# A change to a kernel

A Trainium2 kernel in raw Bass. Each change is traced through the code before it is run; then its result is given, and at the end why.

## The inputs

From the reference program:

~~~python
kernel_name = 'mk_perceiver_d1_seqx_r2_e9bed4'
~~~

The reference program's inputs, by name, type and shape:

~~~text
x: float32 [4, 128, 512]
ctx_1024: float32 [4, 2048, 512]
L0_xattn_Wq: float32 [512, 1024]
L0_xattn_bq: float32 [1024]
L0_xattn_Wk: float32 [512, 1024]
L0_xattn_bk: float32 [1024]
L0_xattn_Wv: float32 [512, 1024]
L0_xattn_bv: float32 [1024]
L0_xattn_Wo: float32 [1024, 512]
L0_xattn_bo: float32 [512]
L0_attn_head_mask: float32 [16]
L0_attn_qkv_w: float32 [1536, 512]
L0_attn_qkv_b: float32 [1536]
L0_attn_fc_w: float32 [512, 512]
L0_attn_fc_b: float32 [512]
L0_ffn_sim_matrix: float32 [512, 16]
L0_ffn_gates: float32 [16]
L0_ffn_q_proj: float32 [16, 512, 128]
L0_ffn_k_proj: float32 [16, 512, 128]
L0_ffn_v_proj: float32 [16, 512, 128]
L0_ffn_o_proj: float32 [16, 128, 512]
~~~

## The kernel

This version passes the check below. Parts that the changes do not touch are left out, as marked.

~~~python
import math
from collections import deque, namedtuple
from contextlib import ExitStack
import concourse.bass as bass
from concourse import mybir
F32 = mybir.dt.float32
F32R = mybir.dt.float32r
I32 = mybir.dt.int32
ALU = mybir.AluOpType
ACT = mybir.ActivationFunctionType
AX = mybir.AxisListType
P = 128
BANK = 512
# ... lines 14 to 17 left out
        self.NB, self.TQ, self.D = x.shape
        self.S = ctx.shape[1] * P
        self.C = self.D // P
# ... lines 21 to 23 left out
        self.NP = self.H // 2
        self.SB = self.S // BANK
        self.NC = self.S // P
        self.HALF = self.NP // 2
LN_STEPS = ("stats_done", "mv_done", "var_done", "std_done", "rstd_done", "xn_done")
def make_identity(nc, pool, ident, sem):
    nc.gpsimd.memset(ident[:], 0.0).then_inc(sem, 1)
    pool.wait_ge(sem, 1)
    nc.gpsimd.affine_select(out=ident[:], in_=ident[:], compare_op=ALU.not_equal, fill=1.0, base=0,
                            pattern=[[-1, P]], channel_multiplier=1).then_inc(sem, 1)
class Shared:
    def __init__(self, ctx, nc, Z):
        sb = lambda name, shape, dt=F32: ctx.enter_context(nc.sbuf_tensor(name, shape, dt))
        self.ident = sb("ident", [P, P])
# ... lines 38 to 51 left out
NEG = -3e38
NORM_EPS = 1e-12
EG = 4
# ... lines 55 to 62 stand in the diff
y01 y10 sp32 sp33 y11 sw3 al3 wt3 sf3 y20 hl2 hl3 wl3 sh2 gn1 sh3 y21 gl1 gt1 y30 wt4 gc1 y31 y02 wl4 y03 y12 y13 y22 y23 y32
wt5 wl5 y33 wl6 wt6"""
def items_of(names):
    items = []
    for name in names.split():
        kind = name.rstrip("0123456789")
        number = name[len(kind):]
# ... lines 70 to 93 stand in the diff
            self.products[t] = items_of(names) + self.products[t] if t == self.LAST else self.products[t] + items_of(names)
        self.outs = [x for t in self.products for x in self.products[t] if x[0] == "o"]
        self.rest = items_of(TAIL)
        self.rest += self.experts()
        self.first = []
# ... lines 99 to 105 stand in the diff
                return
            for y in [x[:2] + (r,) for r in range(4)] if x[0] == "sl" else [x]:
                place_one(y)
        ends = {"sx": "xl", "sw": "al", "sh": "hl"}
        at = {x: n for n, x in enumerate(self.rest)}
        at.update({x: at[ends[x[0]], x[1]] for x in self.rest if x[0] in ends})
        def place_one(x):
            if x in at:
                banks.remove(soonest := min(banks, key=lambda bank: at.get(last[bank], -1)))
                banks.appendleft(soonest)
            bank = banks.popleft()
            banks.append(bank)
            self.bank[x], self.earlier[x], last[bank] = bank, last.get(bank), x
            counts[x[0]] = counts.get(x[0], 0) + 1
            self.nth[x] = counts[x[0]]
# ... lines 121 to 132 stand in the diff
        for x in self.rest:
            place(x)
        units = [x for t in self.products for x in self.products[t] if x[0] == "sl"] + [x for x in self.rest if x[0] == "sl"]
        self.unit = {x[1:]: n for n, x in enumerate(units)}
        self.rank = {b: n for n, b in enumerate(SELF_ORDER)}
        self.y_last = {x[1]: self.nth[x] for x in self.rest if x[0] == "y"}
        outs = [x for x in self.rest if x[0] == "eo"]
        self.last_out = {x[2]: n for n, x in enumerate(outs)}
        self.same_rows = {x: [z for z in outs[:n] if z[2] == x[2]][-1] for n, x in enumerate(outs) if any(z[2] == x[2] for z in outs[:n])}
# ... lines 142 to 148 stand in the diff
        self.filled = {x: 16 * (n // STAGE_SLOTS + 1) for n, x in enumerate(self.staged)}
        self.weight_count, self.splits = {}, {t: [] for t in range(self.LAST + 1)}
        for t, x in work:
            if x[0] != "ctx":
                self.weight_count[x] = len(self.weight_count) + 1
            if t >= 0:
                self.splits[t].append(x)
        self.LAST_WEIGHT = len(self.weight_count)
        loads = [(work[max(n - STAGE_SLOTS, 0)][0], 0, n, x) for n, x in enumerate(self.staged)]
# ... lines 158 to 163 stand in the diff
        rest = []
        follow = {(4, 0): "wt7", (4, 1): "wl7", (5, 0): "wt8", (5, 1): "wl8", (6, 0): "wt9", (6, 1): "wl9", (7, 0): "wt10",
                  (7, 1): "wl10", (8, 0): "wt11", (8, 1): "wl11 eq0 eq1", (8, 3): "es", (9, 0): "wt12", (9, 1): "wl12 ee", (9, 3): "en",
# ... lines 167 to 176 left out
class Tail:
    KINDS = ("sx", "pq", "pk", "sq", "sk", "sv", "tq", "tk", "sl", "sp", "sw", "sf", "sh", "sim", "gl", "y", "eq", "es", "ep", "ea", "eo")
    def __init__(self, ctx, nc, Z, M, G, ps, W, unit_at, kst_at, wo_at, spare_at, attn_at, v_at):
        self.nc, self.Z, self.M, self.G, self.ps, self.W = nc, Z, M, G, ps, W
        NB, C, D, E = Z.NB, Z.C, Z.D, Z.E
        KB = 1024
        at = lambda name, shape, where, dt=F32: nc.alloc_sbuf_tensor_at("t_" + name, shape, dt, offset=where)
        sb = lambda name, shape, dt=F32: ctx.enter_context(nc.sbuf_tensor("t_" + name, shape, dt))
        sem = lambda name: ctx.enter_context(nc.semaphore("t_" + name))
        self.H, self.HD, self.R = 16, SELF_HD, P // SELF_HD
        H, HD, R = self.H, self.HD, self.R
        wk_at, stage_at = M.wv_at + 16 * KB, M.wv_at + 24 * KB
        self.xn = sb("xn", [P, D])
# ... lines 190 to 198 left out
        self.bias = at("bias", [P, 4, D], wk_at)
# ... lines 200 to 204 left out
        self.prob = ([at(f"prob{n}", [P, R, P], unit_at[1] + 2 * n * KB) for n in range(4)]
                     + [at("prob4", [P, R, P], kst_at + 2 * KB), at("prob5", [P, R, P], spare_at)])
# ... lines 207 to 222 left out
        self.mx, self.nmx = part("mx", [P, NB]), part("nmx", [P, NB])
# ... lines 224 to 247 left out
        self.steps = 0
# ... lines 249 to 262 left out
    def sync(self, sp, X, projections, fc_b, qkv_b, out):
        G, NB = self.G, self.Z.NB
        sp.wait_ge(X.k_psum, G.TOTAL)
        for n in range(3):
            sp.dma_start(self.bias[:, n], qkv_b[n:n + 1].broadcast_to([P, self.Z.D])).then_inc(self.bias_in, 16)
        sp.dma_start(self.bias[:, 3], fc_b.rearrange("(a d) -> a d", a=1).broadcast_to([P, self.Z.D])).then_inc(self.bias_in, 16)
        sp.wait_ge(X.pv_done, 2 * G.TOTAL)
# ... lines 270 to 283 left out
    def pool(self, pool, X, item, sim_matrix):
        nc, G, kind = self.nc, self.G, item[0]
        if kind == "const":
            pool.wait_ge(X.pv_done, 2 * G.TOTAL)
# ... lines 288 to 300 left out
    def tensor(self, pe, X, item, bank_free):
        nc, G, Z, kind = self.nc, self.G, self.Z, item[0]
        if kind not in self.KINDS:
            return
        C, R, HD, W, E = Z.C, self.R, self.HD, self.W, Z.E
        ident = self.M.ident
# ... lines 307 to 311 left out
        ps, nth = self.bank(item), G.nth[item]
        def passes(out, a, w, terms):
            for n, (i, j, c) in enumerate(terms):
                mm = nc.tensor.matmul(out, a(i, c), w(j, c), start=n == 0, stop=n == len(terms) - 1)
            return mm
        def turn(parts):
            for n, part in enumerate(parts):
                mm = nc.tensor.transpose(ps[:, n * P:(n + 1) * P], part, ident[:])
# ... lines 320 to 322 left out
        if kind == "sx":
            pe.wait_ge(self.xn_done, item[1] + 1)
            turn([cols(self.xn, c) for c in range(C)]).then_inc(self.psum[kind], 1)
# ... lines 326 to 346 left out
        elif kind == "sp":
            u = G.unit[item[1:]]
            pe.wait_ge(self.norm_done, u + 1)
            turn([self.prob[u % 6][:, g] for g in range(R)]).then_inc(self.psum[kind], 1)
        elif kind == "sw":
# ... lines 352 to 354 left out
            for g in range(R):
                for r in range(R):
                    mm = nc.tensor.matmul(ps[r * HD:(r + 1) * HD, g * P:(g + 1) * P], self.v[k % 2][:, R * g + r],
                                          self.pT[:, k % 2 * R + r, g], start=True, stop=True)
            mm.then_inc(self.psum[kind], 1)
# ... lines 360 to 367 left out
        elif kind == "sim":
            pe.wait_ge(self.const_done, 4)
            pe.wait_ge(self.sq_done, 1)
            for c in range(C):
                mm = nc.tensor.matmul(ps[:, :E], self.ones[:], self.sq[:, c], start=c == 0, stop=c == C - 1)
            mm.then_inc(self.psum[kind], 1)
        elif kind == "gl":
            pe.wait_ge(self.smlo_done, 1)
            for n, b in enumerate(G.group(item[1])):
                pe.wait_ge(self.out["sh"], G.rank[b] + 1)
                terms = [(hh, c) for hh in (self.hhi, self.hlo) for c in range(C)]
                for i, (hh, c) in enumerate(terms):
                    mm = nc.tensor.matmul(ps[:, n * 2 * E:(n + 1) * 2 * E], hh[:, b, c], self.sm_split[:, c],
                                          start=i == 0, stop=i == len(terms) - 1)
            mm.then_inc(self.psum[kind], 1)
        elif kind == "y":
# ... lines 384 to 388 left out
            for i, (hh, ww, c) in enumerate(terms):
                mm = nc.tensor.matmul(ps, hh[:, b, c], ww[:, c], start=i == 0, stop=i == len(terms) - 1)
            mm.then_inc(self.psum[kind], 1)
# ... lines 392 to 394 left out
        elif kind == "es":
            pe.wait_ge(self.out["eq"], 2)
            for b in range(Z.NB):
                mm = nc.tensor.matmul(ps[:, self.tokens(b)], self.eqT[:, 0, self.tokens(b)], self.eqT[:, 1, self.tokens(b)],
                                      start=True, stop=True)
            mm.then_inc(self.psum[kind], 1)
# ... lines 401 to 408 left out
        elif kind == "eo":
# ... lines 410 to 414 left out
            for i, (a, ww) in enumerate(terms):
                mm = nc.tensor.matmul(ps, self.eao[:, a, b], ww[:, e], start=i == 0, stop=i == 2)
            mm.then_inc(self.psum[kind], 1)
    def logits(self, pe, b, bank_free):
        G, R, HD = self.G, self.R, self.HD
# ... lines 420 to 427 left out
        for g in range(R):
            for r in range(R):
                rows = slice(r * HD, (r + 1) * HD)
                mm = self.nc.tensor.matmul(self.bank(("sl", b, r))[:, g * P:(g + 1) * P], self.qT[rows, b, g], self.kT[rows, b, g],
                                           start=True, stop=True)
                if g == R - 1:
                    mm.then_inc(self.psum["sl"], 1)
    def scalar(self, act, X, item):
        nc, G, Z, kind = self.nc, self.G, self.Z, item[0]
        C, R = Z.C, self.R
        nth = G.nth.get(item, 0)
        if kind == "sx":
            b = item[1]
            act.wait_ge(self.psum[kind], nth)
            if nth == 1:
                act.wait_ge(X.v_psum, Z.NC * G.HALVES)
            nc.scalar.copy(self.xT[:, 0, :, self.tokens(b)], self.bank(item).rearrange("p (c t) -> p c t", c=C)).then_inc(self.xhi_done, 1)
        elif kind in ("pq", "pk"):
            g, m = item[1], ("pq", "pk").index(kind)
            if nth == 1:
                act.wait_ge(self.hm_done, 3)
                act.wait_ge(X.pv_done, 4 * (G.TOTAL // 2 - (4, 3)[m]))
                act.wait_ge(X.sum_done, 3 * (G.TOTAL // 4 - 2))
# ... lines 451 to 466 left out
        elif kind == "sl":
# ... lines 468 to 473 left out
            for g in range(R):
                ins = nc.scalar.activation(self.prob[u % 6][:, g], self.bank(item)[:, g * P:(g + 1) * P], ACT.Exp,
                                           bias=self.negm[:, u % 4, g:g + 1], accum_out=self.sums[:, u % 4, g:g + 1])
# ... lines 477 to 515 left out
        elif kind == "ea":
            act.wait_ge(self.psum[kind], nth)
            nc.scalar.copy(self.eao[:, 0, item[1]], self.bank(item)[:, :P]).then_inc(self.eaohi_done, 1)
    def step(self, dve, ins):
        self.steps += 1
        ins.then_inc(self.chain, 1)
        dve.wait_ge(self.chain, self.steps)
# ... lines 523 to 536 left out
    def wide_root(self, dve, x, y):
        V, E = self.nc.vector, x.shape[-1]
# ... lines 539 to 544 left out
    def vector(self, dve, X, item):
        nc, G, Z, M, kind = self.nc, self.G, self.Z, self.M, item[0]
        V, C, R, E, NB = nc.vector, Z.C, self.R, Z.E, Z.NB
        nth = G.nth.get(item, 0)
        stats, mv = M.stats[:].rearrange("p (b s) -> p b s", b=NB), M.mv[:].rearrange("p (b s) -> p b s", b=NB)
        if kind == "ln":
# ... lines 551 to 559 left out
            V.tensor_scalar(self.xn[:], X.xs[:, b], mv[:, b, 0:1], self.rstd[:, b:b + 1], ALU.subtract, ALU.mult).then_inc(self.xn_done, 1)
        elif kind == "lr":
            rows = slice(0, NB - 1)
            if item[1] == 0:
                dve.wait_ge(X.stats_done, rows.stop)
# ... lines 565 to 575 left out
        elif kind in ("sq", "sk"):
# ... lines 577 to 582 left out
            V.tensor_tensor((self.qn, self.kn)[m][:], self.bank(item), self.bias[:, m], ALU.add).then_inc(self.out[kind], 1)
        elif kind == "xf":
# ... lines 585 to 587 left out
            V.tensor_tensor(X.xs[:, b], X.xs[:, b], self.bias[:, 3], ALU.add).then_inc(self.fb_done, 1)
        elif kind == "sv":
# ... lines 590 to 596 left out
            V.tensor_tensor(self.v[(nth - 1) % 2][:], self.bank(item).rearrange("p (h d) -> p h d", h=self.H),
                            self.bias[:, 2].rearrange("p (h d) -> p h d", h=self.H), ALU.add).then_inc(self.out[kind], 1)
# ... lines 599 to 681 left out
        elif kind == "es":
# ... lines 683 to 687 left out
            V.tensor_scalar(self.nmx[:], self.mx[:], -P ** -0.5, None, ALU.mult).then_inc(self.emax_done, NB)
# ... lines 689 to 731 left out
    def gating(self, dve, item):
        V, E = self.nc.vector, self.Z.E
# ... lines 734 to 774 left out
        V, G, NB = self.nc.vector, self.G, self.Z.NB
# ... lines 776 to 782 left out
        ps, acc = self.bank(item), self.acc[t]
# ... lines 784 to 797 left out
def layer(nc, Z, M, x, ctx_in, Wq, bq, Wk, bk, Wv, bv, Wo, bo, q_s, self_w, qkv_b, fc_b, head_maskT, gates,
          sim_matrix, projections, out):
    NB, C, NP, S, SB, NC, D, HD, HALF, HW = Z.NB, Z.C, Z.NP, Z.S, Z.SB, Z.NC, Z.D, Z.HD, Z.HALF, Z.HW
    TOK = NB * P
    SCALE = HD ** -0.5
# ... lines 803 to 809 stand in the diff
    SCALED = range(3 * NC // 4, NC)
    with ExitStack() as ctx:
        sb = lambda name, shape, dt=F32: ctx.enter_context(nc.sbuf_tensor("b_" + name, shape, dt))
        at = lambda name, shape, where, dt=F32: nc.alloc_sbuf_tensor_at("b_" + name, shape, dt, offset=where)
        sem = lambda name: ctx.enter_context(nc.semaphore("b_" + name))
        ps = ctx.enter_context(nc.psum_tensor("b_ps", [P, 8, BANK], F32))
        wk, wv, ident = M.wk, M.wv, M.ident
# ... lines 817 to 819 left out
        V = sb("V", [P, NC, BANK])
        kst_at = nc.sbuf_base
        kst = sb("kst", [P, 2, BANK])
        q = sb("q", [P, 2, P])
        prob_at = nc.sbuf_base
        prob = sb("prob", [P, UNITS, 2, UC, P])
        unit_at = [prob_at + 8 * UC * P * n for n in range(UNITS)]
# ... lines 827 to 829 left out
        mx, sm = sb("mx", [P, 2, SB, P]), sb("sm", [P, 2, SB, P])
        attn_at = nc.sbuf_base
        attnT = sb("attnT", [P, NP, P])
        bqT, bkT, bvT = sb("bqT", [P, NP]), sb("bkT", [P, NP]), sb("bvT", [P, NP])
# ... lines 834 to 841 left out
        xn = at("xn", [P, NB, D], prob_at + 4 * C * HW)
        xhi = at("xhi", [P, C, TOK], prob_at + 4 * C * HW + 4 * NB * D, F32R)
        xlo = at("xlo", [P, NB, D], prob_at + 4 * C * HW, F32R)
        wq_parts = at("wq_parts", [P, 2, 2, C, P], unit_at[4], F32R)
# ... lines 846 to 849 left out
        q_out = at("q_out", [P, QBUFS, TOK], spare_at)
# ... lines 851 to 859 left out
        q_psum, q_done, ones_ready = sem("q_psum"), sem("q_done"), sem("ones_ready")
# ... lines 861 to 864 left out
        k_psum, k_out = sem("k_psum"), sem("k_out")
        s_psum, s_out = sem("s_psum"), sem("s_out")
        v_psum, v_out, o_psum, o_out = sem("v_psum"), sem("v_out"), sem("o_psum"), sem("o_out")
        top_done, mx_done, turn_psum, m_done = sem("top_done"), sem("mx_done"), sem("turn_psum"), sem("m_done")
        max_half, sum_half = sem("max_half"), sem("sum_half")
        spread_psum, sub_done, exp_done = sem("spread_psum"), sem("sub_done"), sem("exp_done")
        sum_done, total_done, pv_done = sem("sum_done"), sem("total_done"), sem("pv_done")
# ... lines 872 to 902 left out
        def _(sp):
# ... lines 904 to 911 left out
            def load_q(i):
                b, j = divmod(i, NP)
                if b == 0:
                    sp.wait_ge(q_stored[j % QBUFS], 16 * (j // QBUFS + 1))
                if i >= 2:
                    sp.wait_ge(s_psum, 2 * SB * (i - 1))
# ... lines 918 to 931 left out
            sp.dma_start(bkT[:], bk.rearrange("(j p) -> p j", p=P), allow_slow_non_contiguous=True).then_inc(bias_in, 16)
# ... lines 933 to 948 left out
        def _(pool):
            pool.dma_start(bqT[:], bq.rearrange("(j p) -> p j", p=P), allow_slow_non_contiguous=True).then_inc(bq_in, 16)
            pool.dma_start(bo_b[:], bo.rearrange("(a d) -> a d", a=1).broadcast_to([P, D])).then_inc(bo_in, 16)
            make_identity(nc, pool, ident, id_ready)
            nc.gpsimd.memset(ones[:], 1.0).then_inc(ones_ready, 1)
            tail.pool_begin(pool, head_maskT, qkv_b, gates)
            def chunk_rest(b, n):
                pool.wait_ge(chi_done, NC * b + n + 1)
                raw_chunk = M.stage[:, G.slot["ctx", b, n]].rearrange("p (c t) -> p c t", c=C)
                nc.gpsimd.tensor_tensor(ctxT[:, 1, :, n * P:(n + 1) * P], raw_chunk,
                                        ctxT[:, 0, :, n * P:(n + 1) * P].bitcast(F32), ALU.subtract).then_inc(clo_pool, 1)
            def mask_rows(item):
# ... lines 961 to 964 left out
                rows = M.stage[:, slot].rearrange("p (c t) -> p c t", c=C)
                nc.gpsimd.tensor_tensor(rows, rows, tail.hmT[:, :, None].broadcast_to([P, C, P]), ALU.mult).then_inc(scaled_done, 1)
            chunk_rest(0, 1)
            chunk_rest(0, 3)
            for j in range(NP):
                if 2 * j + 5 < NC:
                    chunk_rest(0, 2 * j + 5)
                pool.wait_ge(q_done, j + 1)
                pool.dma_start(q_s[j], q_out[:, j % QBUFS]).then_inc(q_stored[j % QBUFS], 16)
            pool.wait_ge(bo_in, 16)
# ... lines 975 to 982 stand in the diff
                        if item[2] not in LO_BY_DVE[item[1]]:
                            chunk_rest(item[1], item[2])
                    else:
# ... lines 986 to 992 stand in the diff
            for item in G.rest:
                tail.pool(pool, X, item, sim_matrix)
        @block.tensor
        def _(pe):
            def bank_free(item):
# ... lines 998 to 1001 left out
                if kind == "k":
                    pe.wait_ge(k_out, old[1] + 1)
                elif kind == "v":
                    pe.wait_ge(v_out, NC * old[1] + old[2] + 1)
                elif kind == "o":
                    pe.wait_ge(o_out, G.outs.index(old) + 1)
                elif kind == "s":
                    pe.wait_ge(s_out, TOTAL)
                    pe.wait_ge(top_done, (SB - 1) * NB * NP)
                elif kind == "m":
                    pe.wait_ge(sub_done, 2 * NB * NP)
                elif kind == "a":
                    pe.wait_ge(o_free, NB * NP)
                else:
                    pe.wait_ge(tail.out[kind], G.nth[old] * (EG if kind == "y" else 1))
            def value_chunk(item):
# ... lines 1018 to 1024 left out
                for m, (a, w, k) in enumerate(terms):
                    mm = nc.tensor.matmul(ps[:, G.bank[item]], ctxT[:, a, k, n * P:(n + 1) * P], wv[:, w, k],
                                          start=m == 0, stop=m == len(terms) - 1)
                mm.then_inc(v_psum, 1)
            def out_product(item):
                _, b, first, last = item
                bank_free(item)
                pe.wait_ge(wo_in, 16 * (2 * b + first // HALF + 1))
                pe.wait_ge(attn_done, NP * b + last)
                for i in range(first, last):
                    mm = nc.tensor.matmul(ps[:, G.bank[item]], attnT[:, i], wo[:, i % HALF], start=i == first, stop=i == last - 1)
                mm.then_inc(o_psum, 1)
            def keys(t):
                b, s, i = t // STEPS, t % SB, t // SB
                bank_free(("k", t))
                if t % STEPS < SB:
                    chunk_lo(pe, b, SB * s + SB - 1)
                if s == 0:
                    weight_lo(pe, ("wk", i))
                terms = [(a, w, k) for a, w in ((0, 0), (1, 0), (0, 1)) for k in range(C)]
                for m, (a, w, k) in enumerate(terms):
                    mm = nc.tensor.matmul(ps[:, G.bank["k", t]], wk[:, i % 2, w, k], ctxT[:, a, k, s * BANK:(s + 1) * BANK],
                                          start=m == 0, stop=m == len(terms) - 1)
                mm.then_inc(k_psum, 1)
            def scores(t):
                i = t // SB
# ... lines 1051 to 1063 stand in the diff
            def turn_top(i):
                pe.wait_ge(mx_done, i + 1)
                pe.wait_ge(sub_done, 2 * i)
                for h in range(2):
                    mm = nc.tensor.transpose(ps[:, MB, h * P:(h + 1) * P], mx[:, h, 0], ident[:])
                mm.then_inc(turn_psum, 1)
            def spread_top(i):
                pe.wait_ge(m_done, i + 1)
                for h in range(2):
                    mm = nc.tensor.matmul(ps[:, MB, (2 + h) * P:(3 + h) * P], tops[:, i % 2, h:h + 1].broadcast_to([P, P]), ident[:],
                                          start=True, stop=True)
                mm.then_inc(spread_psum, 1)
            def weigh(w):
                i, s = divmod(w, SB)
                pe.wait_ge(exp_done, w // 2 + 1)
                for half in range(2):
                    if s == 0 and half == 0 and i > 0:
                        pe.wait_ge(o_free, i)
                    if i < SUMMED and s == SB - 1 and half == 1:
                        pe.wait_ge(total_done, i + 1)
                        for h in range(2):
                            nc.tensor.matmul(ps[h * HD:(h + 1) * HD, OB, P:2 * P], ones[:], total[:, h],
                                             start=False, stop=True, skip_group_check=True)
                    pe.wait_ge(v_out, NC * (i // HALF) + 4 * s + 2 * half + 2)
                    for k in range(4):
                        c, h = 4 * s + 2 * half + k // 2, k % 2
                        col = (i % HALF * 2 + h) * HD
                        rows, weights = slice(h * HD, (h + 1) * HD), prob[:, w // 2 % UNITS, h, c % UC]
                        mm = nc.tensor.matmul(ps[rows, OB, 0:P], V[:, c, col:col + HD], weights, start=c == 0, stop=c == NC - 1)
                        if i >= SUMMED:
                            mm = nc.tensor.matmul(ps[rows, OB, P:2 * P], ones[:], weights, start=False, stop=c == NC - 1,
                                                  skip_group_check=True)
                    mm.then_inc(pv_done, 1)
            pe.wait_ge(id_ready, 2)
            pe.wait_ge(ones_ready, 1)
            for item in G.first:
                if item[0] == "v":
                    value_chunk(item)
                elif item[0] == "x":
# ... lines 1103 to 1109 stand in the diff
                    if j == 0:
                        pe.wait_ge(xT_done, NB)
                    pe.wait_ge(wq_lo, j + 1)
                    if j >= 2:
# ... lines 1114 to 1137 stand in the diff
                        out_product(item)
                    else:
                        tail.tensor(pe, X, item, bank_free)
# ... lines 1141 to 1143 left out
        def _(act):
            def split_hi(item):
                slot = G.slot[item]
                act.wait_ge(filled[slot], G.filled[item])
                if item[0] == "ctx":
# ... lines 1149 to 1151 left out
                    if b > 0:
                        act.wait_ge(k_psum, STEPS * b - SB + n // SB + 1)
                        act.wait_ge(v_psum, NC * (2 * b - 1) + n + 1)
                    nc.scalar.copy(ctxT[:, 0, :, n * P:(n + 1) * P], M.stage[:, slot].rearrange("p (c t) -> p c t", c=C)
                                   ).then_inc(chi_done, 1)
                    return
                if item[0] == "wk":
                    act.wait_ge(k_psum, SB * (item[1] - 1))
                else:
                    act.wait_ge(v_psum, NC * item[1])
                source, hi, _ = weight_parts(Z, M, item, M.stage[:, slot])
                nc.scalar.copy(hi, source).then_inc(whi_done, 1)
            def pre_split(n):
                act.wait_ge(pre_in[n], 16)
                source, hi, _ = weight_parts(Z, M, PRE[n], raw[n])
                nc.scalar.copy(hi, source).then_inc(pre_hi, 1)
            def query_weight(j):
# ... lines 1169 to 1171 left out
                if j >= 2:
                    act.wait_ge(q_psum, j - 1)
                nc.scalar.copy(wq_parts[:, j % 2, 0], wq[:, :, j * P:(j + 1) * P]).then_inc(wq_hi, 1)
            for n in range(C):
                pre_split(n)
            for n in range(3):
                split_hi(("ctx", 0, n))
            act.wait_ge(ln[2], 1)
            nc.scalar.activation(std[:], var[:], ACT.Sqrt).then_inc(ln[3], 1)
            split_hi(("ctx", 0, 3))
            act.wait_ge(bq_in, 16)
            for item in G.first:
# ... lines 1184 to 1190 stand in the diff
                    for n in range(C, len(PRE)):
                        pre_split(n)
                    for n in (6, 7):
                        split_hi(("ctx", 0, n))
                elif item[0] == "v" and item[2] + 4 < NC and item[2] not in (2, 3):
                    split_hi(("ctx", 0, item[2] + 4))
                elif item[0] == "q":
                    j = item[1]
# ... lines 1199 to 1235 stand in the diff
        @block.vector
        def _(dve):
            def chunk_rest(b, n):
                dve.wait_ge(chi_done, NC * b + n + 1)
                raw_chunk = M.stage[:, G.slot["ctx", b, n]].rearrange("p (c t) -> p c t", c=C)
# ... lines 1241 to 1246 left out
            def query_rest(j):
                dve.wait_ge(wq_hi, j + 1)
                nc.vector.tensor_tensor(wq_parts[:, j % 2, 1], wq[:, :, j * P:(j + 1) * P], wq_parts[:, j % 2, 0].bitcast(F32),
                                        ALU.subtract).then_inc(wq_lo, 1)
            def value_out(item):
                _, h, n = item
                dve.wait_ge(v_psum, NC * h + n + 1)
                if h > 0:
                    dve.wait_ge(pv_done, (HALF * h - 1) * ROUNDS + n // 2 + 1)
                nc.vector.tensor_copy(V[:, n], ps[:, G.bank[item]]).then_inc(v_out, 1)
            def residual(item):
                _, b, first, last = item
# ... lines 1259 to 1283 left out
            for b in range(NB):
                nc.vector.tensor_scalar(xn[:, b], xs[:, b], mv[:, b, 0:1], rstd[:, b:b + 1],
                                        ALU.subtract, ALU.mult).then_inc(ln[5], 1)
            dve.wait_ge(bq_in, 16)
            for item in G.first:
                if item[0] == "v":
                    value_out(item)
                    if item[2] + 4 < NC and item[2] % 2 == 0 and item[2] != 2:
                        chunk_rest(0, item[2] + 4)
# ... lines 1293 to 1299 stand in the diff
                    for n in range(C, len(PRE)):
                        pre_rest(n)
                    chunk_rest(0, 6)
                else:
                    j = item[1]
                    if j + 2 < NP:
                        query_rest(j + 2)
            pairs, summed = range(NB * NP), range(SUMMED)
            blocks = lambda unit, s: prob[:, unit % UNITS, :, s * SB:(s + 1) * SB]
            def max_step(i, s):
                dve.wait_ge(s_out, SB * i + s + 1)
                if i == 0 and s == 1:
                    for n in range(QBUFS):
# ... lines 1313 to 1320 stand in the diff
                nc.vector.tensor_tensor(mx[:, :, :2], mx[:, :, :2], mx[:, :, 2:], ALU.max).then_inc(max_half, 1)
                dve.wait_ge(max_half, i + 1)
                nc.vector.tensor_tensor(mx[:, :, 0], mx[:, :, 0], mx[:, :, 1], ALU.max).then_inc(mx_done, 1)
            def max_rows(i):
                dve.wait_ge(turn_psum, i + 1)
                nc.vector.tensor_reduce(tops[:, i % 2], ps[:, MB, :2 * P].rearrange("p (h t) -> p h t", h=2), AX.X, ALU.max
                                        ).then_inc(m_done, 1)
            def below_max(i, a):
                dve.wait_ge(spread_psum, i + 1)
                p = prob[:, (2 * i + a) % UNITS]
                top = ps[:, MB, 2 * P:].rearrange("p (h t) -> p h t", h=2)[:, :, None].broadcast_to([P, 2, UC, P])
                nc.vector.tensor_tensor(p, p, top, ALU.subtract).then_inc(sub_done, 1)
            def sum_step(i, s):
                dve.wait_ge(exp_done, 2 * i + s // 2 + 1)
                if s > 1:
                    dve.wait_ge(sum_done, (SB - 1) * i + s - 1)
                elif i > 0:
                    dve.wait_ge(total_done, i)
                so_far = blocks(2 * i, 0) if s == 1 else sm[:]
                nc.vector.tensor_tensor(sm[:], blocks(2 * i + s // 2, s % 2), so_far, ALU.add).then_inc(sum_done, 1)
            def sum_end(i):
                dve.wait_ge(sum_done, (SB - 1) * (i + 1))
                nc.vector.tensor_tensor(sm[:, :, :2], sm[:, :, :2], sm[:, :, 2:], ALU.add).then_inc(sum_half, 1)
                dve.wait_ge(sum_half, i + 1)
                if i > 0:
                    dve.wait_ge(pv_done, ROUNDS * i)
                nc.vector.tensor_tensor(total[:], sm[:, :, 0], sm[:, :, 1], ALU.add).then_inc(total_done, 1)
            def attention_out(i):
                dve.wait_ge(pv_done, ROUNDS * (i + 1))
                if i > 0:
                    dve.wait_ge(attn_done, i)
                nc.vector.reciprocal(rb[:], ps[:, OB, P:2 * P]).then_inc(rb_done, 1)
                dve.wait_ge(rb_done, i + 1)
                nc.vector.tensor_tensor(scaled[:], ps[:, OB, 0:P], rb[:], ALU.mult).then_inc(o_free, 1)
                dve.wait_ge(o_free, i + 1)
                if i == 0:
                    dve.wait_ge(xbo_done, NB)
                if i >= NP and i % HALF == 0:
                    old = [n for n, x in enumerate(G.outs) if x[1] == i // NP - 1 and x[3] <= i % NP + HALF]
                    dve.wait_ge(o_psum, old[-1] + 1)
# ... lines 1361 to 1394 stand in the diff
                        residual(item)
                    else:
                        tail.vector(dve, X, item)
            for item in G.rest:
                tail.vector(dve, X, item)
def laid_out(inputs):
    import numpy as np
    a = {name: np.asarray(value) for name, value in inputs.items()}
    x, ctx = a["x"], a["ctx_1024"]
    NB, _, D = x.shape
    S, C = ctx.shape[1], D // P
    HW = a["L0_xattn_Wq"].shape[1]
    E = a["L0_ffn_gates"].shape[0]
# ... lines 1408 to 1410 left out
    out = {
        "x": x,
        "ctx": ctx.reshape(NB, S // P, P, C, P).transpose(0, 1, 4, 3, 2).reshape(NB, S // P, P, D),
# ... lines 1414 to 1427 left out
def perceiver_layer(nc, out, x, ctx, Wq, bq, Wk, bk, Wv, bv, Wo, bo, head_maskT, self_w, qkv_b, fc_b,
                    sim_matrix, gates, q_proj, k_proj, v_proj, o_proj):
    Z = Shapes(x, ctx, gates)
# ... lines 1431 to 1433 left out
    with ExitStack() as outer:
        M = Shared(outer, nc, Z)
# ... lines 1436 to 1449 left out
~~~

## The check

Each version is built for the chip and then run in the instruction-level simulator with its race detector on. The run must end, and the outputs must be finite and agree with the reference within bounds. A version can fail by a data race, a semaphore race, a deadlock, NaN or inf, wrong values, a read of memory that it has not written, or a refusal by the build. The simulator fills memory that was never written with NaN and refuses most reads of bytes that still belong to an earlier tile. The race detector takes semaphore waits and drains, with what follows from them, as order. Queue order serves between TensorE's matmuls and transposes, except in the row-tile case below; on another engine it does not order a compute instruction's write after an earlier compute instruction's read, whatever the distance. It also counts as data races, when nothing orders them, two engines on one PSUM bank and 32-partition quadrant, reads included; two matmuls from different row tiles of one tiling mode into one bank and quadrant; and two Pool instructions in which different Q7 cores both read or both write the same 16 partitions, the cores being counted from each operand's start partition. A wait on an engine's compute instruction covers its earlier compute instructions. Most reads of SBUF or PSUM bytes last written under another tensor's name are refused, padding included.

## Change 1, to the kernel above

~~~diff
--- before.py
+++ after.py
@@ -55,8 +55,8 @@
 Cross = namedtuple("Cross", "xs k_psum pv_done v_psum sum_done stats_done chunk_lo")
 NO_BANK = ("ln", "lr", "gate", "xf", "xl", "al", "hl", "wl", "gn", "gt", "gc", "const", "cs", "sr", "wt", "ee", "en")
 TAIL_STEPS = {116: "lr0 lr1", 117: "lr2 lr3", 122: "lr4 ln0", 123: "sx0 xl0", 124: "ln1", 125: "ln2 sx1 gate xl1",
-              127: "sx2 xl2", 128: "pq0 pq1", 129: "pq2", 130: "pq3", 132: "pk0 pk1", 133: "pk2", 134: "pk3", 136: "const",
-              137: "sv0"}
+              127: "sx2 xl2", 128: "pq0 pq1", 129: "pq2", 130: "pq3", 132: "pk0 pk1", 133: "pk2", 134: "pk3", 134: "const",
+              135: "sv0"}
 TAIL = """sl00 sl01 sr00 sl02 xf0 sr01 sv1 sr02 sx3 xl3 sp00 sp01 sl03 sl10 xf1 xf2 sl11 sr03 sr10 sp02 sk3 sl12 sp03 sq3 cs tq3 xf3 tk3
 sw0 al0 sl13 sr11 sp10 sr12 wl0 wt0 sf0 sp11 sv2 sl20 sl21 sr13 sr20 sh0 sp12 sp13 sp20 sw1 al1 sl22 sl23 sr21 sr22 sv3 sf1 sp21
 wt1 wl1 sr23 sl30 hl0 sp22 sp23 sl31 sim hl1 sh1 sw2 sr30 al2 gn0 wl2 wt2 sl32 sl33 gl0 gt0 sr31 gc0 sf2 sp30 y00 sr32 sp31 sr33
@@ -70,24 +70,25 @@
         items.append((kind, int(number)) if kind in ("wt", "wl") else (kind,) + tuple(int(d) for d in number))
     return items
 class Plan:
-    LAG_WEIGH, RING = 8, 4
+    LAG_WEIGH, RING, SCORE_BANKS = 4, 2, (2, 3, 4, 5)
     def __init__(self, Z):
         NB, NC, NP, SB, C = Z.NB, Z.NC, Z.NP, Z.SB, Z.C
         self.STEPS = NP * SB
         self.TOTAL = NB * self.STEPS
-        self.LAST = self.TOTAL + 9
+        self.LAST = self.TOTAL + 7
+        self.ROUNDS = (self.LAST + 1) // 2
         self.HALVES = 2 * NB
         half = self.STEPS // 2
         self.products = {t: [] for t in range(self.LAST + 1)}
         for h in range(1, self.HALVES):
             for n in range(NC):
-                self.products[half * h + 7 + n // SB].append(("v", h, n))
+                self.products[half * h + 4 + 2 * (n // 6)].append(("v", h, n))
         self.outs = []
         for b in range(NB):
             at = b * self.STEPS
             groups = [(at + 27, 0, 4), (at + 42, 4, 8)]
             if b == NB - 1:
-                groups = [(at + 27, 0, 4), (at + 34, 4, 6), (at + 38, 6, 7), (at + 41, 7, 8)]
+                groups = [(at + 27, 0, 4), (at + 33, 4, 6), (at + 35, 6, 7), (at + 39, 7, 8)]
             for t, first, last in groups:
                 self.products[t].append(("o", b, first, last))
         for t, names in TAIL_STEPS.items():
@@ -99,7 +100,7 @@
         for item in "v0 v1 v2 v3 x v4 v5 q0 v6 q1 v7 v8 q2 v9 q3 v10 v11 q4 v12 q5 v13 v14 q6 v15 q7".split():
             self.first.append(("v", 0, int(item[1:])) if item[0] == "v" else ("q", int(item[1:])) if item[0] == "q" else ("x",))
         ring = [x for x in self.first if x[0] == "v"]
-        banks, last = deque(range(self.RING)), {}
+        banks, last = deque(range(4)), {}
         self.bank, self.earlier, self.nth, self.unit, counts = {}, {}, {}, {}, {}
         def place(x):
             if x[0] in NO_BANK or x in self.bank:
@@ -121,12 +122,13 @@
         for x in self.first:
             if x[0] == "v":
                 place(x)
-        for t in range(self.LAST + 1):
-            if t == self.TOTAL:
-                for bank in (4, 5):
+        banks = deque(range(self.RING))
+        for r in range(self.ROUNDS):
+            if 2 * r == self.TOTAL:
+                for bank in self.SCORE_BANKS:
                     banks.append(bank)
                     last[bank] = ("s", self.TOTAL - 1)
-            for x in [("k", t)] * (t < self.TOTAL) + self.products[t]:
+            for x in [("k", t) for t in (2 * r, 2 * r + 1) if t < self.TOTAL] + self.items(r):
                 place(x)
         banks.extend((6, 7))
         last.update({6: ("m",), 7: ("a",)})
@@ -142,7 +144,7 @@
         work = [(2 - self.STEPS, ("ctx", 0, n)) for n in range(NC)]
         work += [(SB * i - 3, ("wk", i)) for i in range(2, NB * NP)]
         work += [(half * h - 6 + c, ("wv", h, c)) for h in range(1, self.HALVES) for c in range(C)]
-        work += [(self.STEPS * b - (4 if b < NB else 3) + n // 2 - n // 6, ("ctx", b, n)) for b in range(1, NB + 1) for n in range(NC)]
+        work += [(self.STEPS * b - 4 + n // 2 - n // 6, ("ctx", b, n)) for b in range(1, NB + 1) for n in range(NC)]
         work.sort(key=lambda w: (w[0], ("ctx", "wk", "wv").index(w[1][0]), w[1]))
         self.staged = [x for _, x in work]
         self.slot = {x: n % STAGE_SLOTS for n, x in enumerate(self.staged)}
@@ -158,6 +160,8 @@
         loads += [(SB * i - 3, 1, i, ("q", i)) for i in range(2, NB * NP)]
         loads += [(half * k + (9 if k % 2 == 0 else 10), 2, k, ("wo", k)) for k in range(1, 2 * NB)]
         self.loads = [x for *_, x in sorted(loads[NC:])]
+    def items(self, r):
+        return self.products[2 * r] + self.products[2 * r + 1]
     def group(self, n):
         return SELF_ORDER[2 * n:2 * n + 2]
     def experts(self):
@@ -803,7 +807,7 @@
     ROUNDS = 2 * SB
     G = Plan(Z)
     TOTAL, LAST, STEPS = G.TOTAL, G.LAST, G.STEPS
-    SCB, MB, OB = 4, 6, 7
+    QB, SCB, MB, OB = 4, 2, 6, 7
     QBUFS, UNITS, UC = 2, 5, 8
     SUMMED = NB * NP - 2
     LO_BY_DVE = [set(range(0, NC, 2))] * NB + [{0, 2, 4}]
@@ -975,8 +979,8 @@
             pool.wait_ge(ln[5], NB)
             for b in range(NB):
                 nc.gpsimd.tensor_tensor(xs[:, b], xs[:, b], bo_b[:], ALU.add).then_inc(xbo_done, 1)
-            for t in range(LAST + 1):
-                for item in G.splits[t]:
+            for r in range(G.ROUNDS):
+                for item in G.splits[2 * r] + G.splits[2 * r + 1]:
                     if item[0] == "ctx":
                         if item[1] == NB and item[2] in SCALED:
                             mask_rows(item)
@@ -986,7 +990,7 @@
                         pool.wait_ge(whi_done, G.weight_count[item])
                         source, hi, lo = weight_parts(Z, M, item, M.stage[:, G.slot[item]])
                         nc.gpsimd.tensor_tensor(lo, source, hi.bitcast(F32), ALU.subtract).then_inc(wlo_done, 1)
-                for item in G.products[t]:
+                for item in G.items(r):
                     tail.pool(pool, X, item, sim_matrix)
             for i in range(QBUFS):
                 pool.wait_ge(q_stored[i], 16 * (NP // QBUFS))
@@ -1051,13 +1055,15 @@
                 if t % SB == 0:
                     pe.wait_ge(q_in[i % 2], 16 * (i // 2 + 1))
                 pe.wait_ge(k_out, t + 1)
-                if t > 0:
-                    pe.wait_ge(s_out, t)
-                    pe.wait_ge(top_done, (SB - 1) * ((t - 1) // SB) + (t - 1) % SB)
+                if t < 2:
+                    pe.wait_ge(v_out, NC)
+                else:
+                    pe.wait_ge(s_out, t - 1)
+                    pe.wait_ge(top_done, (SB - 1) * ((t - 2) // SB) + (t - 2) % SB)
                 for c in range(SB):
                     for h in range(2):
                         rows = slice(h * HD, (h + 1) * HD)
-                        mm = nc.tensor.matmul(ps[:, SCB + h, c * P:(c + 1) * P], kst[rows, t % 2, c * P:(c + 1) * P], q[rows, i % 2],
+                        mm = nc.tensor.matmul(ps[:, SCB + 2 * (t % 2) + h, c * P:(c + 1) * P], kst[rows, t % 2, c * P:(c + 1) * P], q[rows, i % 2],
                                               start=True, stop=True)
                         if c == SB - 1:
                             mm.then_inc(s_psum, 1)
@@ -1103,7 +1109,7 @@
                     for b in range(NB):
                         pe.wait_ge(ln[5], b + 1)
                         for c in range(C):
-                            mm = nc.tensor.transpose(ps[:, SCB + b, c * P:(c + 1) * P], xn[:, b, c * P:(c + 1) * P], ident[:])
+                            mm = nc.tensor.transpose(ps[:, QB + b, c * P:(c + 1) * P], xn[:, b, c * P:(c + 1) * P], ident[:])
                         mm.then_inc(xT_psum, 1)
                 else:
                     j = item[1]
@@ -1114,24 +1120,27 @@
                         pe.wait_ge(q_done, j - 1)
                     terms = [(w, a, c) for w, a in ((0, 0), (0, 1), (1, 0)) for c in range(C)]
                     for m, (w, a, c) in enumerate(terms):
-                        mm = nc.tensor.matmul(ps[:, SCB + j % 2, :TOK], wq_parts[:, j % 2, w, c],
+                        mm = nc.tensor.matmul(ps[:, QB + j % 2, :TOK], wq_parts[:, j % 2, w, c],
                                               xlo[:, :, c * P:(c + 1) * P] if a else xhi[:, c].rearrange("p (b t) -> p b t", b=NB),
                                               start=m == 0, stop=m == len(terms) - 1)
                     mm.then_inc(q_psum, 1)
-            for t in range(LAST + 1):
-                w, i = t - G.LAG_WEIGH, (t - SB) // SB
-                if t < TOTAL:
-                    keys(t)
-                if t % SB == 1 and 0 <= i < NB * NP:
-                    turn_top(i)
-                if t % SB == 2 and 0 <= i < NB * NP:
-                    spread_top(i)
-                if 1 <= t <= TOTAL:
-                    scores(t - 1)
-                if w >= 2 and w % 2 == 0:
-                    weigh(w - 2)
-                    weigh(w - 1)
-                for item in G.products[t]:
+            for r in range(G.ROUNDS):
+                steps, unit = (2 * r, 2 * r + 1), r - G.LAG_WEIGH
+                complete = r // 2 - 1 if r % 2 == 0 else -1
+                if 2 * r < TOTAL:
+                    for t in steps:
+                        keys(t)
+                if 0 <= complete < NB * NP:
+                    turn_top(complete)
+                if 2 * r < TOTAL:
+                    for t in steps:
+                        scores(t)
+                if 0 <= complete < NB * NP:
+                    spread_top(complete)
+                if unit >= 0:
+                    weigh(2 * unit)
+                    weigh(2 * unit + 1)
+                for item in G.items(r):
                     if item[0] == "v":
                         value_chunk(item)
                     elif item[0] == "o":
@@ -1184,7 +1193,7 @@
                 if item[0] == "x":
                     for b in range(NB):
                         act.wait_ge(xT_psum, b + 1)
-                        nc.scalar.copy(xhi[:, :, b * P:(b + 1) * P], ps[:, SCB + b].rearrange("p (c t) -> p c t", c=C)
+                        nc.scalar.copy(xhi[:, :, b * P:(b + 1) * P], ps[:, QB + b].rearrange("p (c t) -> p c t", c=C)
                                        ).then_inc(xhi_done, 1)
                     for j in range(2):
                         query_weight(j)
@@ -1199,37 +1208,43 @@
                     act.wait_ge(q_psum, j + 1)
                     if j >= QBUFS:
                         act.wait_ge(q_stored[j % QBUFS], 16 * (j // QBUFS))
-                    nc.scalar.activation(q_out[:, j % QBUFS], ps[:, SCB + j % 2, :TOK], ACT.Identity, bias=bqT[:, j:j + 1]
+                    nc.scalar.activation(q_out[:, j % QBUFS], ps[:, QB + j % 2, :TOK], ACT.Identity, bias=bqT[:, j:j + 1]
                                          ).then_inc(q_done, 1)
                     if j + 2 < NP:
                         query_weight(j + 2)
             act.wait_ge(bias_in, 32)
-            for t in range(LAST + 1):
-                if t < TOTAL:
-                    i = t // SB
-                    act.wait_ge(k_psum, t + 1)
-                    if t >= 2:
-                        act.wait_ge(s_psum, 2 * (t - 1))
-                    nc.scalar.activation(kst[:, t % 2], ps[:, G.bank["k", t]], ACT.Identity,
-                                         bias=bkT[:, i % NP:i % NP + 1]).then_inc(k_out, 1)
-                if 1 <= t <= TOTAL:
-                    unit, s = (t - 1) // 2, (t - 1) % 2
-                    act.wait_ge(s_psum, 2 * t)
-                    if t == 1:
-                        act.wait_ge(q_psum, NP)
-                    if s == 0 and unit >= UNITS:
-                        act.wait_ge(pv_done, 4 * (unit - UNITS + 1))
-                        act.wait_ge(sum_done, 3 * ((unit - UNITS) // 2) + 2 * ((unit - UNITS) % 2) + 1)
-                    nc.scalar.copy(prob[:, unit % UNITS, :, s * SB:(s + 1) * SB], ps[:, SCB:SCB + 2].rearrange("p h (c t) -> p h c t", c=SB)
-                                   ).then_inc(s_out, 1)
-                unit = 2 * ((t - SB - 3) // SB) + (t + 1) % SB
-                if t % SB in (3, 0) and 0 <= unit < 2 * NB * NP:
-                    act.wait_ge(sub_done, unit + 1)
-                    p = prob[:, unit % UNITS]
-                    nc.scalar.activation(p, p, ACT.Exp, scale=SCALE).then_inc(exp_done, 1)
-                for item in G.splits[t]:
+            def key_out(t):
+                act.wait_ge(k_psum, t + 1)
+                if t >= 2:
+                    act.wait_ge(s_psum, 2 * (t - 1))
+                nc.scalar.activation(kst[:, t % 2], ps[:, G.bank["k", t]], ACT.Identity,
+                                     bias=bkT[:, t // SB % NP:t // SB % NP + 1]).then_inc(k_out, 1)
+            def scores_out(t):
+                unit, s, at = t // 2, t % 2, SCB + 2 * (t % 2)
+                act.wait_ge(s_psum, 2 * (t + 1))
+                if t == 0:
+                    act.wait_ge(q_psum, NP)
+                if s == 0 and unit >= UNITS:
+                    act.wait_ge(pv_done, 4 * (unit - UNITS + 1))
+                    act.wait_ge(sum_done, 3 * ((unit - UNITS) // 2) + 2 * ((unit - UNITS) % 2) + 1)
+                nc.scalar.copy(prob[:, unit % UNITS, :, s * SB:(s + 1) * SB], ps[:, at:at + 2].rearrange("p h (c t) -> p h c t", c=SB)
+                               ).then_inc(s_out, 1)
+            def exponent(unit):
+                act.wait_ge(sub_done, unit + 1)
+                p = prob[:, unit % UNITS]
+                nc.scalar.activation(p, p, ACT.Exp, scale=SCALE).then_inc(exp_done, 1)
+            for r in range(G.ROUNDS):
+                for t in (2 * r, 2 * r + 1):
+                    if r % 2 == 1 and 0 <= r - 3 < 2 * NB * NP:
+                        exponent(r - 3 + t % 2)
+                    if t < TOTAL:
+                        key_out(t)
+                if 2 * r < TOTAL:
+                    scores_out(2 * r)
+                    scores_out(2 * r + 1)
+                for item in G.splits[2 * r] + G.splits[2 * r + 1]:
                     split_hi(item)
-                for item in G.products[t]:
+                for item in G.items(r):
                     tail.scalar(act, X, item)
             for item in G.rest:
                 tail.scalar(act, X, item)
@@ -1293,7 +1308,7 @@
                 elif item[0] == "x":
                     for b in range(NB):
                         dve.wait_ge(xhi_done, b + 1)
-                        nc.vector.tensor_tensor(xlo[:, b].rearrange("p (c t) -> p c t", c=C), ps[:, SCB + b].rearrange("p (c t) -> p c t", c=C),
+                        nc.vector.tensor_tensor(xlo[:, b].rearrange("p (c t) -> p c t", c=C), ps[:, QB + b].rearrange("p (c t) -> p c t", c=C),
                                                 xhi[:, :, b * P:(b + 1) * P].bitcast(F32), ALU.subtract).then_inc(xT_done, 1)
                     for j in range(2):
                         query_rest(j)
@@ -1313,8 +1328,8 @@
                         dve.wait_ge(q_stored[n], 16 * (NP // QBUFS))
                 if s > 1:
                     dve.wait_ge(top_done, (SB - 1) * i + s - 1)
-                so_far = blocks(2 * i, 0) if s == 1 else mx[:]
-                nc.vector.tensor_tensor(mx[:], ps[:, SCB:SCB + 2].rearrange("p h (c t) -> p h c t", c=SB), so_far, ALU.max
+                so_far, at = blocks(2 * i, 0) if s == 1 else mx[:], SCB + 2 * (s % 2)
+                nc.vector.tensor_tensor(mx[:], ps[:, at:at + 2].rearrange("p h (c t) -> p h c t", c=SB), so_far, ALU.max
                                         ).then_inc(top_done, 1)
             def max_end(i):
                 dve.wait_ge(top_done, (SB - 1) * (i + 1))
@@ -1361,34 +1376,32 @@
                 nc.vector.tensor_scalar(attnT[:, i % NP], scaled[:], bvT[:, i % NP:i % NP + 1], None, ALU.add
                                         ).then_inc(attn_done, 1)
             dve.wait_ge(bias_in, 32)
-            for t in range(LAST + 1):
-                i, r = divmod(t, SB)
-                if r == 0 and i - 2 in summed:
-                    sum_step(i - 2, 1)
-                if r == 0 and i - 1 in pairs:
-                    max_step(i - 1, 3)
-                    max_end(i - 1)
-                if r == 1 and i - 3 in pairs:
-                    attention_out(i - 3)
-                if r == 1 and i - 1 in pairs:
-                    max_rows(i - 1)
-                if r == 1 and i - 2 in summed:
-                    sum_step(i - 2, 2)
-                    sum_step(i - 2, 3)
-                if r == 2 and i - 1 in pairs:
-                    below_max(i - 1, 0)
-                if r == 2 and i in pairs:
-                    max_step(i, 1)
-                if r == 2 and i - 1 in pairs:
-                    below_max(i - 1, 1)
-                if r == 3 and i - 2 in summed:
-                    sum_end(i - 2)
-                if r == 3 and i in pairs:
-                    max_step(i, 2)
-                for item in G.splits[t]:
+            for r in range(G.ROUNDS):
+                i = r // 2
+                if r % 2 == 0:
+                    if i - 1 in pairs:
+                        max_step(i - 1, 2)
+                        max_step(i - 1, 3)
+                        max_end(i - 1)
+                    if i - 3 in summed:
+                        attention_out(i - 3)
+                    if i - 1 in pairs:
+                        max_rows(i - 1)
+                        below_max(i - 1, 0)
+                        below_max(i - 1, 1)
+                else:
+                    if i in pairs:
+                        max_step(i, 1)
+                    if i - 1 in summed:
+                        for s in range(1, SB):
+                            sum_step(i - 1, s)
+                        sum_end(i - 1)
+                    if i - 2 in pairs and i - 2 not in summed:
+                        attention_out(i - 2)
+                for item in G.splits[2 * r] + G.splits[2 * r + 1]:
                     if item[0] == "ctx" and item[2] in LO_BY_DVE[item[1]]:
                         chunk_rest(item[1], item[2])
-                for item in G.products[t]:
+                for item in G.items(r):
                     if item[0] == "v":
                         value_out(item)
                     elif item[0] == "o":
~~~

### Trace

**Step 1. The hunks in order.**
- TAIL_STEPS: `136: "const"` becomes `134: "const"`, and sv0 moves from 137 to 135.
- Plan: LAG_WEIGH 4, RING 2, SCORE_BANKS (2,3,4,5), LAST TOTAL+7, a new ROUNDS, and new steps for v and o.
- The first ring is `deque(range(4))`, then a ring of banks 0 and 1. Placement goes by rounds and banks 2-5 join at TOTAL.
- Work times for ctx NB move one step earlier. `items(r)` joins two steps.
- QB=4 and SCB=2: q uses banks 4/5 and xT banks 4 to 7, scores use pairs 2/3 and 4/5.
- Pool, PE, ACT and DVE loops go from steps to rounds. `scores` has new waits.
- ACT gains key_out, scores_out and exponent. DVE max_step reads the alternating pair, and the DVE order is rewritten.

**Step 2. Sizes.** TAIL_STEPS and LAST fit NB=4, NP=8, SB=4, NC=16: STEPS=32, TOTAL=128, old LAST 137, new LAST 135, ROUNDS (136)//2=68. Units run 0..63. `unit = r - 4` at r=67 gives 63, so every weigh is issued. The name ROUNDS in `layer` remains 8, and the loops use `G.ROUNDS`, so there is no clash.

**Step 3. Score banks.** Are banks 2-5 free for scores 0 and 1? Banks 2/3 held first-phase values, and `pe.wait_ge(v_out, NC)` covers all sixteen. Banks 4/5 held q, read by ACT before its first key_out. `pe.wait_ge(k_out, t + 1)` waits on a later ACT instruction and so covers those reads. The DVE reads of xT come before its last value_out. At t=6 the pair 2/3 was used by t=4: `s_out >= 5` and `top_done >= 3*1+0`; DVE reads no PSUM for s=0. At t=7, `top_done >= 4` covers max_step(1,1). At t=127 it asks s_out 126 and top_done 3*31+1. max_step itself waits on s_out, so ACT and DVE do not meet in the bank.

**Step 4. Does the max chain close a cycle?** At r=2i, PE does keys, then turn_top(i-1), needing mx_done. DVE begins that round with max_step(i-1,2), (i-1,3), max_end, whose scores were issued at r=2i-1. PE then issues scores, and spread_top needs max_rows. Between them stands attention_out(i-3), needing pv_done 8(i-2), that is unit 2i-5, weighed at r=2i-1. At r=2i+1, scores(4i+3) needs top_done 3i+1, and max_step(i,1) opens that DVE round. No cycle appears here.

**Step 5. Exponents, sums and weighing.** ACT at odd r does exponents r-3 and r-2. At r=5 these are units 2 and 3, whose below_max(1) ran in DVE round 4. PE weighs unit 2 at r=6. For the sums, DVE round 2i+3 does pair i, whose exponents are at ACT round 2i+3. sum_end(i) asks pv_done 8i, unit 2i-1 at PE round 2i+3; DVE's max_step(i+1,1) precedes it, so PE's scores are not held. total_done for pair i is wanted at PE round 2i+5, two rounds later. Last pairs: attention 29 at r=64, 30 at r=65, 31 at r=67, with units 59, 61 and 63 weighed by then.

**Step 6. Reuse of prob.** scores_out of unit u asks pv_done for unit u-5, weighed at round u-1. For u=2j+6 it asks sum_done 3j+3, all of pair j, done at DVE round 2j+3. For u=63 it asks pair 29, the last summed one. These are met.

**Step 7. Values.** For h=1, n=0..5 fall at step 20 (r=10), n=6..11 at r=11, n=12..15 at r=12. value_out n=5 asks pv_done 24+3, inside unit 6, weighed at r=10 before the items. n=15 asks 32, unit 7 at r=11. Unit 8 at r=12 needs chunks up to 7, produced by r=11; unit 9 at r=13 needs all sixteen. Fine with a two-bank ring, since each chunk waits on v_out of an older one. For the context, b=1 chunk 0 is split at r=14 and asks k_psum 29 (keys 28, same round, earlier in PE); chunk 7 at r=15 precedes keys(33) at r=16.

**Step 8. Output products.** b=3: step 123 (r=61) needs pair 27, finished at DVE r=60. Step 129 (r=64) needs pair 29 at r=64, step 131 (r=65) pair 30, step 135 (r=67) pair 31. In each round the attention call precedes the items on DVE.

**Step 9. The tail schedule.** The new line reads `133: "pk2", 134: "pk3", 134: "const"`. Is a step's list merged when its key repeats? This is a Python dict literal: the later value replaces the earlier one, without an error. So TAIL_STEPS[134] is "const" and `pk3` vanishes. Does another place supply it? `for t, names in TAIL_STEPS.items():` is its only route into products. TAIL lists sk3, sq3, tq3 and tk3 but no pk item; `self.experts()` is left out, though its name and kinds concern the expert part.

**Step 10. What the loss reaches.** Items pq and pk run for g=0..3, and logits reads `self.kT[rows, b, g]` for every g in range(R), R=4. Batch 3 has its own sk3/tk3 route, so pk3 is what fills group 3 of kT for batches 0-2. `sl00`, at the head of TAIL, calls for b=0 with g=3. The waits of logits (lines 420 to 427) and pk's evacuation (451 to 466) are left out.

**Step 11. Hang or unwritten read?** PE's read of kT group 3 must, in a version that passes the race detector, follow a semaphore wait that implies pk3's evacuation. Such a threshold likely counts pk3's increment. With only pk0, pk1 and pk2 issued the count stays one short. The items later in TAIL include no pk product, so no increment that could fill it can arrive. PE then stops at sl00, and everything behind it waits. Were the wait computed from the plan instead, kT's group 3 would be read with no writer, a memory fault. The build has no printed lookup of ("pk", 3) that would raise an error.

**Step 12. Weighing.** The round rewrite itself holds on the printed lines. The duplicated key removes one product with certainty on every schedule. The forecast is a hang at the first self-attention logits, with a read of unwritten kT as the alternative because the exact wait is not printed.

Verdict before the run: it deadlocks (chance of passing: 4 in 100).

### Result

The version deadlocked.

~~~text
DeadlockException: Deadlock detected!
simulate(): machine quiescent with 26 timeline(s) still parked — deadlock:
  core 0 I-11060: parked on SemWait { wait: SyncWait { sync_type: semaphore, id: 231, ant_name: Some("t_max_done"), wait_mode: sem_ge_imm, wait_value: Some(1), wait_reg: None }, receive_overhead_ns: 8 }
  core 0 I-13149: parked on SemWait { wait: SyncWait { sync_type: semaphore, id: 182, ant_name: Some("t_sl_psum"), wait_mode: sem_ge_imm, wait_value: Some(1), wait_reg: None }, receive_overhead_ns: 7 }
[cut]
~~~

## Trying a fix

Steps 9 to 11 found it: the repeated key 134 drops `pk3`. The printed waits, `t_max_done` and `t_sl_psum` at 1, fit the first logits never completing; the rest is cut. One entry must hold both items, `pk3` first, as before the change.

~~~diff
--- before.py
+++ after.py
@@ -56,5 +56,5 @@
 NO_BANK = ("ln", "lr", "gate", "xf", "xl", "al", "hl", "wl", "gn", "gt", "gc", "const", "cs", "sr", "wt", "ee", "en")
 TAIL_STEPS = {116: "lr0 lr1", 117: "lr2 lr3", 122: "lr4 ln0", 123: "sx0 xl0", 124: "ln1", 125: "ln2 sx1 gate xl1",
-              127: "sx2 xl2", 128: "pq0 pq1", 129: "pq2", 130: "pq3", 132: "pk0 pk1", 133: "pk2", 134: "pk3", 134: "const",
+              127: "sx2 xl2", 128: "pq0 pq1", 129: "pq2", 130: "pq3", 132: "pk0 pk1", 133: "pk2", 134: "pk3 const",
               135: "sv0"}
 TAIL = """sl00 sl01 sr00 sl02 xf0 sr01 sv1 sr02 sx3 xl3 sp00 sp01 sl03 sl10 xf1 xf2 sl11 sr03 sr10 sp02 sk3 sl12 sp03 sq3 cs tq3 xf3 tk3
~~~

With both items under one key, `pk3` is issued in round 67 and group 3 of `kT` gets its writer, so `sl00` can start. `const` stays ahead of `sv0`. The added product shifts the bank rotation, but `place` and `bank_free` follow it from the plan. The remaining risk is a race or an order cycle in the tail that the early stop hid, since many tail waits are not printed. Chance of passing: 82 in 100.

The patched version passed the check.

The run confirms that restoring `pk3` cures the fault, and the check found no second fault in the tail; the patched version was not run on a chip. The patch adds no wait beyond those of `pk3` itself and gives up nothing of the change. "One entry must hold both items" is too strong: `135: "const sv0"` beside a lone `134: "pk3"` gives the same order in round 67. The tie to the first logits rests on left-out waits.

## Why change 1 failed

A Python dict literal that repeats a key keeps only the last value, without an error. The rule comes from the code's language. Before the change `const` stood under 136 and `pk3` under 134, so the keys were distinct and both items were issued.

On a chip (not run) a wait that no instruction satisfies hangs too: the Trainium skill's page on debugging hangs names unsatisfiable semaphore waits as a cause.

The trace in hindsight. Step 9 decided it, seeing that "the later value replaces the earlier one". One clause of step 7 is wrong, "each chunk waits on v_out of an older one": a round's keys are placed first, so chunks 0, 1, 6, 7, 12 and 13 of h=1 follow keys in the two banks, for which `bank_free` waits on `k_out`. It does not alter the forecast.

Step 10's claim that batch 3 has its own sk3/tk3 route rests on item names, and step 11's count on left-out waits of `logits`. The first result settles step 11's doubt: execution hung and no unwritten `kT` was reported. The pass fits step 12's view that the round rewrite is sound, since the patched version keeps all of it and differs from the failing one only in this entry.

To carry over. When a change moves entries in a schedule written as a dict literal, check that no key now occurs twice, then check that every item whose result a later wait or read needs is still issued.
